# A change to a kernel

A Trainium2 kernel in raw Bass. Each change is traced through the code before it is run; then its result is given, and at the end why.

## The inputs

From the reference program:

~~~python
kernel_name = 'mk_flamingo_gated_d2_seqx_r4_80f387'
~~~

The reference program's inputs, by name, type and shape:

~~~text
x: float32 [8, 112, 512]
ctx_2048: float32 [8, 375, 512]
g_xattn: float32 [2]
g_ffn: float32 [2]
L0_xattn_decay: float32 []
L0_xattn_W_in: float32 [512, 512]
L0_xattn_b_in: float32 [512]
L0_xattn_W_out: float32 [512, 512]
L0_xattn_b_out: float32 [512]
L0_xattn_gamma: float32 [512]
L0_xattn_beta: float32 [512]
L0_ffn_router_w: float32 [32, 512]
L0_ffn_gate_w: float32 [32, 192, 512]
L0_ffn_up_w: float32 [32, 192, 512]
L0_ffn_down_w: float32 [32, 512, 192]
L1_xattn_W_fc: float32 [512, 512]
L1_xattn_b_fc: float32 [512]
L1_xattn_W_q: float32 [512, 512]
L1_xattn_b_q: float32 [512]
L1_xattn_W_k: float32 [512, 512]
L1_xattn_b_k: float32 [512]
L1_xattn_W_v: float32 [512, 512, 1, 1]
L1_xattn_b_v: float32 [512]
L1_ffn_w_router: float32 [2, 512]
L1_ffn_w_fc: float32 [2, 2048, 512]
L1_ffn_w_proj: float32 [2, 512, 2048]
~~~

## The kernel

This version passes the check below. Parts that the changes do not touch are left out, as marked.

~~~python
from contextlib import ExitStack
import numpy as np
import concourse.bass as bass
from concourse import mybir
F32 = mybir.dt.float32
BF16 = mybir.dt.bfloat16
I32 = mybir.dt.int32
U32 = mybir.dt.uint32
ACT = mybir.ActivationFunctionType
ALU = mybir.AluOpType
AX = mybir.AxisListType
B, S, T, D = 8, 112, 375, 512
N = B * S
P = 128
KD = D // P
E0, TOP, I0 = 32, 4, 192
E1, HID = 2, 2048
H, DG = 16, 32
TC = T // 3
UB = H // 2
GB = H // 4
EPS = 1e-5
SCALE = 1.0 / float(np.sqrt(DG))
NB0 = (N * TOP + E0 * (P - 1)) // P
NB0 += NB0 % 2
NP0 = NB0 // 2
NPL = E0 // 2
NB1 = (N + E1 * (P - 1)) // P
IH = I0 // 2
CH = 512
NCH = HID // CH
GU = KD * 2 * I0
# ... lines 33 to 35 left out
C_BIN, C_BFC, C_BQ, C_BK, C_GX, C_GF, C_DEC, C_PID = 0, 4, 8, 12, 16, 18, 20, 21
NCOL = 24
FILLS = (NB0 - E0) // 4 * 16
T_LAST, T_DONE = 62, 64
A_X = 0
A_K = A_X + B * D
A_V = A_K + B * KD * T
A_W = A_V + 3 * B * D
A_WFC, A_WQ, A_WK, A_WV = (A_W + i * KD * D for i in range(4))
A_SUP = A_WV + KD * D
A_C = A_SUP + KD * T
A_Z = A_C + 2 * KD * D
A_HT = A_Z + B * D
A_FREE = A_HT + KD * N
A_END = A_FREE + RW0
A_RING = [A_FREE, A_C, A_Z + 4 * D + 4 * I0 + 4 * P + 2 * D, A_V + 3 * (B - 2) * D]
A_CST = A_C + 3600
A_G0 = [a + i * D for a in (A_FREE, A_C) for i in range(4)]
A_BV = A_FREE + 4 * D
A_REF = A_WK
A_QT = A_C
A_CH = [A_W, A_K]
A_XT1 = A_K + RW1
A_Y1 = A_XT1 + NB1 * D
A_L1 = A_Y1 + NB1 * D
def build(nc, x_in, ctx_in, wfc_in, wq_in, wk_in, wv_in, win_in, wout_in, cols_in, gamma_in, beta_in,
          bout_in, bv_in, rw0_in, rw1_in, gu_in, dn_in, ch_in, ident_in, sel_in, iota_in, tri_in, ones_in, out):
    h0_dram = nc.dram_tensor("h0_rows", [N, D], F32, kind="Internal").ap()
    y0_dram = nc.dram_tensor("y0_slots", [NB0 * P, D], F32, kind="Internal").ap()
    h1_dram = nc.dram_tensor("h1_rows", [N, D], F32, kind="Internal").ap()
    y1_dram = nc.dram_tensor("y1_slots", [NB1 * P, D], F32, kind="Internal").ap()
    out_rows = out.rearrange("b s d -> s b d")
    with ExitStack() as ctx:
        def sb(name, shape, dt=F32):
            return ctx.enter_context(nc.sbuf_tensor(name, shape, dt))
        def sem(name):
            return ctx.enter_context(nc.semaphore(name))
        arena = sb("arena", [P, A_END])
        def at(off, words, parts=P):
            return arena[0:parts, off:off + words]
# ... lines 76 to 103 left out
        ident = sb("ident", [P, P])
# ... lines 105 to 110 left out
        veps = sb("veps", [S, B])
# ... lines 112 to 117 left out
        lidx = sb("lidx", [P, NB0 + 2], U32)
        slot_u = sb("slot_u", [S, B * TOP], U32)
        wt = sb("wt", [S, B * TOP])
        table = sb("table", [1, 96], I32)
        table2 = sb("table2", [1, 64], I32)
        idxb = sb("idxb", [P, 2], U32)
        nmx = sb("nmx", [S, 2, 2])
        psum_e = sb("psum_e", [S, 2, 4])
        rinv = sb("rinv", [S, 2, 4])
        ps = ctx.enter_context(nc.psum_tensor("ps", [P, 8, 512], F32))
        names = """ld_kv ld_wk ld_wv ld_ctx1 ld_ctx ld_x ld_sum ld_cst ld_small ld_bv gates_ready u_done kv_mm kv_ev
            ch_ready s1_mm s1_ready sum_mm sum_ready bc_mm y_added beta_ready bv_ready z_ready x_based veps_ready rstd_ready h_ready h_stored
            tr_mm tr_ev lg_mm lg_ev ediff_ready eexp_ready ready_m rank_mm ready_r list_mm list_ready dve_done
            pool_done w_ready x0_landed x1_landed t_mm t_ev u_mm silu_done h_mul h_mm h_ev d_mm y_ev y0_stored y1_stored
            w0_landed w1_landed w2_landed w3_landed gath0 gath1 gath2 gath3 gath4 gath5 gath6 gath7 comb_done
            ref_mm ref_ev rt_mm rt_add qk0_landed qk1_landed s_mm mx_ready e_done pt_mm pt_ev pv_mm o_ev f_mm o_done
            c0_landed c1_landed ln_done dve_seen t1_mm t1_ev u1_mm half_done l_done h1_mm h1_ev d1_mm y1_ev y1_done out_ready out_stored
            lidx_copied idx_seen zeros_ready bq_ready r0_landed r1_landed l1_idx pe_seen zero_ready filled summ_zeroed""".split()
        sems = {n: sem(n) for n in names}
        q = type("Sems", (), sems)
        block = ctx.enter_context(nc.Block())
        def dispatch_views(E, C, NB):
            pairs = B * C
            off = [A_Z]
            def take(words, parts=S):
                a = off[0]
                off[0] += words
                assert off[0] <= A_FREE
                return at(a, words, parts)
# ... lines 147 to 176 left out
        def pair(off, words, parts=P):
            return [at(off + i * words, words, parts) for i in range(2)]
# ... lines 179 to 186 left out
        A_AT = A_Z
# ... lines 188 to 190 left out
        A_VB = A_AT + 4 * T + 7 * S
        vb = [at(A_VB + i * 3 * D, 3 * D, TC).rearrange("p (c d) -> p c d", c=3) for i in range(2)]
        A_KB = A_VB + 6 * D
        kb = [at(A_KB + i * KD * T, KD * T).rearrange("p (k t) -> p k t", k=KD) for i in range(2)]
        A_QB = A_KB + 2 * KD * T
        qb = [at(A_QB + i * 2 * KD * S, 2 * KD * S).rearrange("p (k a s) -> p k a s", k=KD, a=2) for i in range(2)]
        assert A_QB + 4 * KD * S <= A_END
        refT = at(A_REF, KD * N).rearrange("p (k n) -> p k n", k=KD)
        qT = at(A_QT, KD * N).rearrange("p (k n) -> p k n", k=KD)
        xT1 = at(A_XT1, NB1 * D).rearrange("p (j k n) -> p j k n", j=NB1, k=KD)
        y1 = at(A_Y1, NB1 * D).rearrange("p (j d) -> p j d", j=NB1)
        hf = pair(A_L1, CH)
        lk = pair(A_L1 + 2 * CH, CH)
        aT = [a.rearrange("p (k n) -> p k n", k=KD) for a in pair(A_L1 + 4 * CH, CH)]
        xg1 = [at(A_L1 + 6 * CH + i * D, D) for i in range(2)]
        g1 = [at(A_RING[0] - 8 * D + i * D, D, S) for i in range(8)]
        assert A_L1 + 6 * CH + 2 * D <= A_W
        gx0, gx1, gf0, gf1 = (gates[0:S, i:i + 1] for i in range(4))
        def last_pair(eng):
            return eng.value_load(table[0:1, T_LAST:T_LAST + 1], min_val=NPL - 1, max_val=NP0 - 1)
        @block.sync
        def _(sp):
            def load(dst, src, s):
                sp.dma_start(dst, src).then_inc(s, 16)
            load(cols[:], cols_in, q.ld_kv)
            load(wfc, wfc_in.rearrange("p (k d) -> p k d", k=KD), q.ld_kv)
# ... lines 217 to 232 left out
            load(wq, wq_in.rearrange("p (k d) -> p k d", k=KD), q.ld_small)
            sp.wait_ge(q.zero_ready, 1)
            slots = y0_dram.rearrange("(j p) d -> p j d", p=P)
            zeros4 = zero_rows.rearrange("p (o d) -> p o d", o=1).to_broadcast([P, 4, D])
            for j in range(E0, NB0, 4):
                sp.dma_start(slots[:, j:j + 4], zeros4).then_inc(q.filled, 16)
            sp.wait_ge(q.sum_mm, 1)
            load(iota, iota_in[:, 0:P], q.ld_cst)
# ... lines 241 to 247 left out
            def load_expert(e, slot):
                dst = at(A_RING[slot], GU)
                sp.dma_start(dst, gu_in[bass.ds(e, 1)].rearrange("e p n -> (e p) n")).then_inc(landed[slot], 16)
                dst = at(A_RING[slot] + GU, 2 * D, IH)
                sp.dma_start(dst, dn_in[bass.ds(e, 1)].rearrange("e p n -> (e p) n")).then_inc(landed[slot], 16)
            load_expert(0, 0)
            load_expert(1, 1)
            load_expert(3, 3)
            sp.wait_ge(q.list_ready, 1)
            load_expert(2, 2)
            for e in range(NR0 - 1):
                sp.wait_ge(landed[e], 32)
                sp.sem_inc(q.w_ready, 1)
            def next_expert(e, slot, rounds):
                ahead = (slot + NR0 - 1) % NR0
                sp.wait_ge(landed[ahead], rounds)
                sp.sem_inc(q.w_ready, 1)
                done = sp.value_load(table[0:1, bass.ds(e + T_DONE, 1)], min_val=2, max_val=NB0 + 1)
                sp.wait_ge(q.d_mm, done)
                load_expert(e + NR0, slot)
# ... lines 268 to 270 left out
            for e in range((E0 - NR0) // NR0 * NR0, E0 - NR0):
                next_expert(e, e % NR0, 32 * ((e + NR0 - 1) // NR0 + 1))
            sp.wait_ge(landed[(E0 - 1) % NR0], 32 * ((E0 - 1) // NR0 + 1))
            sp.sem_inc(q.w_ready, 1)
            sp.wait_ge(q.d_mm, last_pair(sp) * 2 + 3)
            load(bv, bv_in, q.ld_bv)
            def load_chunk(c, slot, s):
                for a in range(4):
                    w = RW1 // 4
                    sp.dma_start(at(A_CH[slot] + a * w, w), ch_in[c, :, a * w:(a + 1) * w]).then_inc(s, 16)
            staged = (q.qk0_landed, q.qk1_landed)
            def stage_kv(b, par):
                s = staged[par]
                sp.dma_start(kb[par], ctxk[:, bass.ds(b, 1)].rearrange("p b k t -> p (b k) t")).then_inc(s, 16)
                sp.dma_start(vb[par], vals[:, bass.ds(b * 3, 3)]).then_inc(s, 16)
            def stage_q(b, par):
                s = staged[par]
                for h in range(4):
                    rows = slice(h * DG, (h + 1) * DG)
                    sp.dma_start(qb[par][rows, :, h % 2], qT[rows, :, bass.ds(b * S, S)]).then_inc(s, 16)
            sp.wait_ge(q.ref_mm, 8)
            sp.wait_ge(q.kv_ev, 11 * B)
            stage_kv(0, 0)
            stage_kv(1, 1)
            sp.wait_ge(q.ref_ev, 12)
            sp.wait_ge(q.zeros_ready, 1)
            stage_q(0, 0)
            stage_q(1, 1)
# ... lines 299 to 301 left out
            def store_normalized(b):
                sp.wait_ge(q.h_ready, b + (2 * B + 1))
                sp.dma_start(h1_dram[bass.ds(b * S, S), :], z1).then_inc(q.h_stored, 16)
            with sp.Fori(1, B // 2) as i:
                for par in range(2):
# ... lines 307 to 321 left out
            for j in range(NB1):
                sp.wait_ge(q.y1_ev, NB1 * (NCH - 1) + j + 1)
                sp.dma_start(y1_dram[j * P:(j + 1) * P, :], y1[:, j]).then_inc(q.y1_done, 16)
            for t in range(B):
                sp.wait_ge(q.out_ready, t + 1)
# ... lines 327 to 329 left out
        def _(pool):
            pool.memset(zero_rows, 0.0).then_inc(q.zero_ready, 1)
            pool.memset(summ, 0.0).then_inc(q.summ_zeroed, 1)
            pool.memset(mhalf[:], -0.5).then_inc(q.pool_done, 1)
            pool.wait_ge(q.pool_done, 1)
            def root(n):
                pool.wait_ge(q.veps_ready, n + 1)
                pool.tensor_tensor(rstd[:], veps[:], mhalf[:], ALU.pow).then_inc(q.rstd_ready, 1)
            root(0)
            pool.wait_ge(q.beta_ready, 1)
            for t in range(B):
                pool.tensor_tensor(x[:, t], x[:, t], beta, ALU.add).then_inc(q.x_based, 1)
            root(1)
            root(2)
            landed = (q.x0_landed, q.x1_landed)
            def token_column(j, par):
                pool.tensor_copy(idxb[:, par:par + 1], lidx[:, bass.ds(j, 1)]).then_inc(q.lidx_copied, 1)
            def gather(par, bufs, rows):
                pool.indirect_dma_start(out=bufs[par], out_offset=None, in_=rows,
                                        in_offset=bass.IndirectOffsetOnAxis(ap=idxb[:, par:par + 1], axis=0)
                                        ).then_inc(landed[par], 16)
            pool.wait_ge(q.list_ready, 1)
            pool.wait_ge(q.h_stored, 16 * B)
            for par in range(2):
                token_column(par, par)
                pool.wait_ge(q.lidx_copied, par + 1)
                gather(par, xg, h0_dram)
            def gather_pair(i):
                for par in range(2):
                    pool.wait_ge(q.t_mm, i * 2 + (par - 1))
                    token_column(i * 2 + par, par)
                    pool.wait_ge(q.lidx_copied, i * 2 + (par + 1))
                    pool.sem_inc(q.idx_seen, 1)
                    gather(par, xg, h0_dram)
# ... lines 364 to 375 left out
            for n in range(B * TOP):
                if n >= 8:
                    pool.wait_ge(q.comb_done, n - 7)
                pool.indirect_dma_start(out=g0[n % 8], out_offset=None, in_=y0_dram,
                                        in_offset=bass.IndirectOffsetOnAxis(ap=slot_u[:, n:n + 1], axis=0)
                                        ).then_inc(gath[n % 8], 16)
            root(3)
            pool.wait_ge(q.bv_ready, 1)
            for t in range(B):
                pool.tensor_tensor(x[:, t], x[:, t], bv, ALU.add).then_inc(q.x_based, 1)
            pool.wait_ge(q.x_based, 2 * B)
            pool.memset(at(A_QB, 4 * KD * S), 0.0).then_inc(q.zeros_ready, 1)
            with pool.Fori(0, B) as b:
                pool.wait_ge(q.veps_ready, b + 5)
                pool.tensor_tensor(rstd[:, 0:1], veps[:, 0:1], mhalf[:, 0:1], ALU.pow).then_inc(q.rstd_ready, 1)
            pool.wait_ge(q.list_ready, 2)
            pool.wait_ge(q.h_stored, 16 * 2 * B)
            for j in range(NB1):
                par = j % 2
                if j >= 2:
                    pool.wait_ge(q.t1_mm, j - 1)
                pool.tensor_copy(idxb[:, par:par + 1], lidx[:, j:j + 1]).then_inc(q.l1_idx, 1)
                pool.wait_ge(q.l1_idx, j + 1)
                pool.indirect_dma_start(out=xg1[par], out_offset=None, in_=h1_dram,
                                        in_offset=bass.IndirectOffsetOnAxis(ap=idxb[:, par:par + 1], axis=0)
                                        ).then_inc((q.r0_landed, q.r1_landed)[par], 16)
            pool.wait_ge(q.y1_done, 16 * NB1)
            for t in range(B):
                pool.indirect_dma_start(out=g1[t], out_offset=None, in_=y1_dram,
                                        in_offset=bass.IndirectOffsetOnAxis(ap=slot_u[:, t:t + 1], axis=0)
                                        ).then_inc(gath[t], 16)
        @block.scalar
        def _(act):
            act.wait_ge(q.ld_kv, 48)
            act.activation(gates[:, 4:5], cols[:, C_DEC:C_DEC + 1], ACT.Sigmoid).then_inc(q.gates_ready, 1)
# ... lines 411 to 434 left out
            d = disp0["m8"][:, :, 0:TOP]
            act.activation(wt[:].rearrange("p (b k) -> p b k", b=B), d, ACT.Exp).then_inc(q.eexp_ready, 1)
            kv(5)
            stored = (q.y0_stored, q.y1_stored)
            def silu(j, par):
                act.wait_ge(q.u_mm, j + 1)
                act.activation(sg[par], ps[:, 2 + par, 0:I0], ACT.Silu).then_inc(q.silu_done, 1)
            def y_out(j, par, i):
                act.wait_ge(q.d_mm, j + 2)
                if i is not None:
                    act.wait_ge(stored[par], i * 16)
                act.activation(yb[par], ps[:, 6 + par, :], ACT.Copy).then_inc(q.y_ev, 1)
                act.wait_ge(q.y_ev, j + 1)
                act.dma_start(y0_dram[bass.ds(j * P, P), :], yb[par]).then_inc(stored[par], 16)
            act.wait_ge(q.filled, FILLS)
            silu(0, 0)
            silu(1, 1)
# ... lines 452 to 454 left out
            def act_pair(i):
                for par in range(2):
                    silu(i * 2 + par, par)
                    y_out(i * 2 + (par - 2), par, i - 1)
# ... lines 459 to 466 left out
            with act.Fori(6, B) as b:
                kv(b)
            act.wait_ge(q.bq_ready, 1)
            for n in range(16):
                act.wait_ge(q.ref_mm, n + 1)
# ... lines 472 to 476 left out
            def exps(u, par, place):
                act.wait_ge(q.mx_ready, u + 1)
                for h in range(2):
                    ins = act.activation(prob[par][:, h], ps[0:S, 2 * par + h, 0:T], ACT.Exp,
                                         bias=nmx[:, par, h:h + 1],
                                         accum_out=psum_e[:, place // 2, place % 2 + 2 * h:place % 2 + 2 * h + 1])
                ins.then_inc(q.e_done, 1)
            def out_rows(u, grp, bank):
                act.wait_ge(q.pv_mm, u + 1)
                act.activation(oT, ps[:, bank, 0:S], ACT.Copy).then_inc(q.o_ev, 1)
            def exp_unit(u, n, grp, b=None):
                exps(u, n % 2, n % 4)
                if n % 2 == 0 and grp is not None:
                    out_rows(u - 1, grp, 6 + (n // 2 - 1) % 2)
                if n == 6 and b is not None:
                    turned_rows(b - 1, 7)
            def turned_rows(b, bank):
                act.wait_ge(q.tr_mm, b + (2 * B + 1))
                act.activation(hT1.rearrange("p k s -> p (k s)"), ps[:, bank, 0:KD * S], ACT.Copy).then_inc(q.tr_ev, 1)
# ... lines 496 to 503 left out
            act.activation(wt[:, 0:B], disp1["m8"][:, :, 0:1].rearrange("p b k -> p (b k)"), ACT.Exp
                           ).then_inc(q.eexp_ready, 1)
            def l1(c, j):
                s = c * NB1 + j
                act.wait_ge(q.u1_mm, s + 1)
                act.activation(hf[j % 2], ps[:, j % 2, :], ACT.Copy, scale=0.5).then_inc(q.half_done, 1)
            def l1_sq(s, par):
                act.wait_ge(q.h1_mm, s + 1)
                act.activation(aT[par].rearrange("p k n -> p (k n)"), ps[:, 2 + par, :], ACT.Square
                               ).then_inc(q.h1_ev, 1)
# ... lines 514 to 523 left out
        def _(pe):
# ... lines 525 to 570 left out
            def transposes(n, t):
                pe.wait_ge(q.h_ready, n * B + t + 1)
                for k in range(KD):
                    ins = pe.transpose(ps[:, 6 + t % 2, k * S:(k + 1) * S], z[:, t, k * P:(k + 1) * P], ident[0:S, 0:S])
                ins.then_inc(q.tr_mm, 1)
# ... lines 576 to 588 left out
            def ranks(n, v, E):
                pe.wait_ge(q.ready_m, n + 1)
                mm = v["m"].rearrange("p (b e) -> p b e", b=B)
                pe.matmul(ps[0:S, 6, 0:B * E], tri, v["m"], start=True, stop=False)
                for t in range(B - 1):
                    ins = pe.matmul(ps[0:S, 6, (t + 1) * E:B * E].rearrange("p (b e) -> p b e", e=E), ones_b[:, 0:S],
                                    mm[:, t:t + 1].to_broadcast([S, B - 1 - t, E]), start=False, stop=(t == B - 2))
                for t in range(B):
                    ins = pe.matmul(ps[:, 7, 0:E], ones_b, mm[:, t], start=(t == 0), stop=(t == B - 1))
                ins.then_inc(q.rank_mm, 1)
            def token_list(n, v, pairs, NB):
                pe.wait_ge(q.ready_r, n + 1)
                for c in range(pairs):
                    ins = pe.matmul(ps[:, 6, 0:2 * NB], v["rm"][:, c], v["q2"][:, c].rearrange("p a j -> p (a j)"),
                                    start=(c == 0), stop=(c == pairs - 1))
                ins.then_inc(q.list_mm, 1)
# ... lines 605 to 618 left out
            def blk_t(j, par, i):
                pe.wait_ge(landed[par], i * 16 + 16)
                if not isinstance(j, int) or j >= 2:
                    pe.wait_ge(q.t_ev, j - 1)
                for k in range(KD):
                    ins = pe.transpose(ps[:, par, k * P:(k + 1) * P], xg[par][:, k * P:(k + 1) * P], ident[:])
                ins.then_inc(q.t_mm, 1)
            pe.sem_inc(q.d_mm, 1)
            def blk_up(j, par, off):
                pe.wait_ge(q.t_ev, j + 1)
                if not isinstance(j, int) or j >= 2:
                    pe.wait_ge(q.h_mul, j - 1)
                for k in range(KD):
                    ins = pe.matmul(ps[:, 2 + par, 0:2 * I0], xT[par][:, k], ring[:, bass.ds(off + k * 2 * I0, 2 * I0)],
                                    start=(k == 0), stop=(k == KD - 1))
                ins.then_inc(q.u_mm, 1)
            def blk_h(j, par):
                pe.wait_ge(q.h_mul, j + 1)
                if not isinstance(j, int) or j >= 2:
                    pe.wait_ge(q.h_ev, j - 1)
                for k in range(2):
                    ins = pe.transpose(ps[0:IH, 4 + par, k * P:(k + 1) * P], hm[par][:, k * IH:(k + 1) * IH], ident[:])
                ins.then_inc(q.h_mm, 1)
            def blk_d(j, par, off, free=None):
                pe.wait_ge(q.h_ev, j + 1)
                if free is not None:
                    pe.wait_ge(q.y_ev, free)
                elif not isinstance(j, int) or j >= 2:
                    pe.wait_ge(q.y_ev, j - 1)
                for k in range(2):
                    ins = pe.matmul(ps[:, 6 + par, :], hmT[par][:, k], ring[0:IH, bass.ds(off + GU + k * D, D)],
                                    start=(k == 0), stop=(k == 1))
                ins.then_inc(q.d_mm, 1)
            def place(j):
                return pe.value_load(table2[0:1, bass.ds(j, 1)], min_val=min(A_RING), max_val=max(A_RING))
            def step(j, par, i, h=True, d=True):
                e = pe.value_load(table[0:1, bass.ds(j, 1)], min_val=0, max_val=E0 - 1)
                off = place(j)
                pe.wait_ge(q.w_ready, e + 1)
                blk_up(j, par, off)
                if h:
                    blk_h(j - 1, 1 - par)
                blk_t(j + 1, 1 - par, i + par)
                if d:
                    blk_d(j - 2, par, place(j - 2))
            pe.wait_ge(q.list_ready, 1)
            pe.wait_ge(q.kv_ev, 11 * 6)
            blk_t(0, 0, 0)
# ... lines 667 to 712 left out
            def scores(u, b2, par, n):
                if n == 0:
                    pe.wait_ge(landed_qk[par], b2 * 96 + 96)
                if not isinstance(u, int) or u >= 2:
                    pe.wait_ge(q.e_done, u - 1)
                for h in range(2):
                    g, rows = n // 2, slice(h * 2 * DG, (h + 1) * 2 * DG)
                    ins = pe.matmul(ps[0:S, 2 * (n % 2) + h, 0:T], qb[par][rows, g, n % 2], kb[par][rows, g],
                                    start=True, stop=True)
                ins.then_inc(q.s_mm, 1)
            def turn_probs(u, n):
                pe.wait_ge(q.e_done, u + 1)
                if not isinstance(u, int) or u >= 1:
                    pe.wait_ge(q.pt_ev, u)
                for i in range(6):
                    c, h = i // 2, i % 2
                    ins = pe.transpose(ps[0:TC, 4 + i // 3, (i % 3) * S:(i % 3 + 1) * S],
                                       prob[n % 2][:, h, c * TC:(c + 1) * TC], ident[0:S, 0:S])
                ins.then_inc(q.pt_mm, 1)
            def weigh(u, grp, par, n):
                pe.wait_ge(q.pt_ev, u + 1)
                if n % 2 == 0:
                    pe.wait_ge(q.o_done, grp + 1)
                bank = 6 + n // 2 % 2
                for h in range(2):
                    lo = (n % 2 + 2 * h) * DG
                    hd = n // 2 * 4 + n % 2 + 2 * h
                    for c in range(3):
                        ins = pe.matmul(ps[lo:lo + DG, bank, 0:S], vb[par][:, c, hd * DG:(hd + 1) * DG],
                                        pT[:, 2 * c + h], start=(c == 0), stop=(c == 2))
                ins.then_inc(q.pv_mm, 1)
            def turn_out(grp, n):
                pe.wait_ge(q.o_ev, grp + 1)
                pe.transpose(ps[0:S, 6 + n // 2 % 2, P:2 * P], oT, ident[:]).then_inc(q.f_mm, 1)
            def turn_rows(b):
                pe.wait_ge(q.h_ready, b + (2 * B + 1))
                for k in range(KD):
                    ins = pe.transpose(ps[:, 7, k * S:(k + 1) * S], z1[:, k * P:(k + 1) * P], ident[0:S, 0:S])
                ins.then_inc(q.tr_mm, 1)
            def router_rows(b):
                pe.wait_ge(q.tr_ev, b + (2 * B + 1))
                for k in range(KD):
                    ins = pe.matmul(ps[0:S, 6, 448:448 + E1], hT1[:, k], rw1[:, k * E1:(k + 1) * E1],
                                    start=(k == 0), stop=(k == KD - 1))
                ins.then_inc(q.lg_mm, 1)
# ... lines 758 to 788 left out
            with pe.Fori(1, B // 2 - 1) as i:
                att_pair(i)
            att_pair(B // 2 - 1, last=True)
            pe.wait_ge(q.o_done, GB * B + 2)
            turn_rows(B - 1)
            pe.wait_ge(q.lg_ev, 2 * B - 1)
            router_rows(B - 1)
            ranks(1, disp1, E1)
            token_list(1, disp1, B, NB1)
            for j in range(NB1):
                pe.wait_ge((q.r0_landed, q.r1_landed)[j % 2], 16 * (j // 2 + 1))
                if j >= 2:
                    pe.wait_ge(q.t1_ev, j - 1)
                if j == 0:
                    pe.wait_ge(q.list_ready, 2)
                for k in range(KD):
                    ins = pe.transpose(ps[:, 6 + j % 2, k * P:(k + 1) * P], xg1[j % 2][:, k * P:(k + 1) * P], ident[:])
                ins.then_inc(q.t1_mm, 1)
            pe.wait_ge(q.t1_ev, NB1)
            places = [pe.value_load(table[0:1, j:j + 1], min_val=0, max_val=E1 - 1) for j in range(NB1)]
            def up1(s, c, j):
                if j == 0:
                    pe.wait_ge(q.ch_ready, c + 1)
                if not isinstance(s, int) or s >= 2:
                    pe.wait_ge(q.l_done, s - 1)
                off = places[j] * (RW1 // E1) + chunk_base(c)
                for k in range(KD):
                    ins = pe.matmul(ps[:, j % 2, :], xT1[:, j, k], ring[:, bass.ds(off + k * CH, CH)],
                                    start=(k == 0), stop=(k == KD - 1))
                ins.then_inc(q.u1_mm, 1)
            def turn1(s, j):
                pe.wait_ge(q.l_done, s + 1)
                if not isinstance(s, int) or s >= 2:
                    pe.wait_ge(q.h1_ev, s - 1)
                for k in range(KD):
                    ins = pe.transpose(ps[:, 2 + j % 2, k * P:(k + 1) * P], lk[j % 2][:, k * P:(k + 1) * P], ident[:])
                ins.then_inc(q.h1_mm, 1)
            def down1(s, c, j):
                pe.wait_ge(q.h1_ev, s + 1)
                if not isinstance(s, int) or s >= 2:
                    pe.wait_ge(q.y1_ev, s - 1)
                off = places[j] * (RW1 // E1) + chunk_base(c) + KD * CH
                for k in range(KD):
                    ins = pe.matmul(ps[:, 4 + j % 2, :], aT[j % 2][:, k], ring[:, bass.ds(off + k * D, D)],
                                    start=(k == 0), stop=(k == KD - 1))
                ins.then_inc(q.d1_mm, 1)
            def chunk_base(c):
                return (c % 2) * (A_CH[1] - A_CH[0]) + A_CH[0]
            def chunk_steps(c, first=False):
                for j in range(NB1):
                    s = c * NB1 + j
                    up1(s, c, j)
                    if not first or j >= 1:
                        turn1(s - 1, (j - 1) % NB1)
                    if not first or j >= 2:
                        down1(s - 2, c if j >= 2 else c - 1, (j - 2) % NB1)
            chunk_steps(0, first=True)
            with pe.Fori(1, NCH) as c:
                chunk_steps(c)
            s = NCH * NB1
            turn1(s - 1, NB1 - 1)
            down1(s - 2, NCH - 1, NB1 - 2)
            down1(s - 1, NCH - 1, NB1 - 1)
        @block.vector
        def _(dve):
            count = [0]
            def chain(ins):
                count[0] += 1
                ins.then_inc(q.dve_done, 1)
                dve.wait_ge(q.dve_done, count[0])
            def layer_stats(rows):
                for t in range(B):
                    ins = dve.bn_stats(stats[:, t], rows[:, t])
                chain(ins)
                for t in range(B):
                    ins = dve.bn_aggr(mv[:, t], stats[:, t])
                chain(ins)
                dve.tensor_scalar(veps[:], mv[:, :, 1], EPS, None, ALU.add).then_inc(q.veps_ready, 1)
            def normalize(n, rows, s):
                dve.wait_ge(q.rstd_ready, n + 1)
                for t in range(B):
                    dve.tensor_scalar(z[:, t], rows[:, t], mv[:, t, 0:1], rstd[:, t:t + 1], ALU.subtract, ALU.mult
                                      ).then_inc(s, 1)
# ... lines 872 to 876 left out
            chain(dve.tensor_reduce(gates[:, 5:6], r_row, AX.X, ALU.add))
            dve.tensor_scalar(bq[:], cols[:, C_BQ:C_BQ + KD], SCALE, None, ALU.mult).then_inc(q.bq_ready, 1)
            chain(dve.tensor_scalar(bC[:], cols[:, C_BIN:C_BIN + KD], gates[:, 5:6], None, ALU.mult))
            def decayed(b):
                for k in range(KD):
                    n = b * KD + k
                    if n >= 2:
                        dve.wait_ge(q.u_done, n - 1)
                    dve.tensor_tensor_reduce(prod_rows[n % 2], ctxk[:, b, k], r_row, 1.0, 0.0, ALU.mult, ALU.add,
                                             uT[:, k, b:b + 1]).then_inc(q.u_done, 1)
# ... lines 887 to 902 left out
            dve.wait_ge(q.sum_mm, 1)
            dve.wait_ge(q.summ_zeroed, 1)
            dve.scalar_tensor_tensor(out=summ[0:B], in0=ps[0:B, 7, :], scalar=1.0 / T, in1=bout, op0=ALU.mult, op1=ALU.add
                                     ).then_inc(q.sum_ready, 1)
            for t in range(B):
                dve.wait_ge(q.bc_mm, t + 1)
                dve.wait_ge(q.z_ready, t + 1)
                dve.tensor_tensor(z[:, t], z[:, t], ps[0:S, 6 + t % 2, :], ALU.add).then_inc(q.y_added, 1)
            dve.wait_ge(q.y_added, B)
            layer_stats(z)
# ... lines 913 to 924 left out
            def turned(n, t):
                dve.wait_ge(q.tr_mm, n * B + t + 1)
                dve.tensor_copy(hT[:, :, t * S:(t + 1) * S],
                                ps[:, 6 + t % 2, 0:KD * S].rearrange("p (k s) -> p k s", k=KD)).then_inc(q.tr_ev, 1)
            def logits(n, m, E, lg):
                for t in range(B + 1):
                    if t < B:
                        turned(n, t)
                    if t >= 1:
                        u = t - 1
                        dve.wait_ge(q.lg_mm, m * B + u + 1)
                        dve.tensor_copy(lg[:, u], ps[0:S, 6 + u % 2, 448:448 + E]).then_inc(q.lg_ev, 1)
                dve.wait_ge(q.lg_ev, (m + 1) * B)
            def sort(n, v, E, C, NB):
                pairs = B * C
                oh = v["oh"].rearrange("p (c e) -> p c e", e=E)
                dve.wait_ge(q.rank_mm, n + 1)
                chain(dve.tensor_scalar(v["cnti"], ps[:, 7, 0:E], float(P - 1), None, ALU.add))
                chain(dve.memset(v["ones"], 1.0))
                chain(dve.tensor_scalar(v["cnti"], v["cnti"], 7, None, ALU.logical_shift_right))
                chain(dve.tensor_copy(v["nb"], v["cnti"]))
                if n == 0:
                    chain(dve.tensor_scalar(v["nb"], v["nb"], 1.0, None, ALU.max))
# ... lines 948 to 988 left out
                qf = v["qf"].rearrange("p (c o) -> p c o", o=1)
                io = iota[0:S].rearrange("p (o r) -> p o r", o=1)
                dve.tensor_tensor(v["rm"], io.to_broadcast([S, pairs, P]), rf.to_broadcast([S, pairs, P]), ALU.is_equal)
                chain(dve.tensor_tensor(v["qm"], io[:, :, 0:NB].to_broadcast([S, pairs, NB]),
                                        qf.to_broadcast([S, pairs, NB]), ALU.is_equal))
                tn = tile_no.rearrange("p (c o) -> p c o", o=1 if C == TOP else TOP)[:, :, 0:1]
                dve.tensor_tensor(v["q2"][:, :, 0], v["qm"], tn.to_broadcast([S, pairs, NB]), ALU.mult)
                dve.tensor_scalar(v["q2"][:, :, 1], v["qm"], cols[0:S, C_PID:C_PID + 1], None, ALU.mult
                                  ).then_inc(q.ready_r, 1)
                dve.wait_ge(q.list_mm, n + 1)
                chain(dve.tensor_scalar(v["la"], ps[:, 6, 0:NB], float(S), None, ALU.mult))
                dve.tensor_tensor(lidx[:, 0:NB], v["la"], ps[:, 6, NB:2 * NB], ALU.add).then_inc(q.list_ready, 1)
            dve.memset(lidx[:, NB0:NB0 + 2], 0)
            v = disp0
            dve.wait_ge(q.filled, FILLS)
            logits(0, 0, E0, lg0)
            dve.wait_ge(q.h_stored, 16 * B)
            for t in range(B):
                ins = dve.max(v["m8"][:, t], lg0[:, t])
# ... lines 1008 to 1015 left out
                              ALU.subtract).then_inc(q.ediff_ready, 1)
            dve.wait_ge(q.ld_cst, 64)
            oh = v["oh"].rearrange("p (c e) -> p c e", e=E0)
            chain(dve.tensor_tensor(oh, iota[0:S, 0:E0].rearrange("p (o e) -> p o e", o=1).to_broadcast([S, B * TOP, E0]),
                                    v["idf"].rearrange("p (c o) -> p c o", o=1).to_broadcast([S, B * TOP, E0]),
                                    ALU.is_equal))
            chain(dve.tensor_reduce(v["slot"].rearrange("p (b e) -> p b e", b=B),
                                    v["oh"].rearrange("p (b k e) -> p b e k", b=B, k=TOP), AX.X, ALU.add))
            dve.tensor_copy(v["m"], v["slot"]).then_inc(q.ready_m, 1)
            dve.wait_ge(q.eexp_ready, 1)
            wt3 = wt[:].rearrange("p (b k) -> p b k", b=B)
            chain(dve.tensor_reduce(veps[:], wt3, AX.X, ALU.add))
            chain(dve.reciprocal(veps[:], veps[:]))
            chain(dve.tensor_scalar(veps[:], veps[:], gf0, None, ALU.mult))
            chain(dve.tensor_tensor(wt3, wt3, veps[:].rearrange("p (b o) -> p b o", o=1).to_broadcast([S, B, TOP]),
                                    ALU.mult))
            sort(0, v, E0, TOP, NB0)
            def t_ev(j, par):
                dve.wait_ge(q.t_mm, j + 1)
                dve.tensor_copy(xT[par].rearrange("p k n -> p (k n)"), ps[:, par, :]).then_inc(q.t_ev, 1)
            def mul(j, par):
                dve.wait_ge(q.silu_done, j + 1)
                dve.tensor_tensor(hm[par], sg[par], ps[:, 2 + par, I0:2 * I0], ALU.mult).then_inc(q.h_mul, 1)
            def h_ev(j, par):
                dve.wait_ge(q.h_mm, j + 1)
                dve.tensor_copy(hmT[par].rearrange("p k n -> p (k n)"), ps[0:IH, 4 + par, 0:2 * P]).then_inc(q.h_ev, 1)
# ... lines 1042 to 1047 left out
            def dve_pair(i):
                for par in range(2):
                    j = i * 2 + par
                    h_ev(j - 1, 1 - par)
                    mul(j, par)
                    t_ev(j + 1, 1 - par)
# ... lines 1054 to 1061 left out
            for k in range(B * TOP):
                t = k // TOP
                dve.wait_ge(gath[k % 8], 16 * (k // 8 + 1))
                if k % TOP:
                    dve.wait_ge(q.comb_done, k)
                dve.scalar_tensor_tensor(out=x[:, t], in0=g0[k % 8], scalar=wt[:, k:k + 1], in1=x[:, t],
                                         op0=ALU.mult, op1=ALU.add).then_inc(q.comb_done, 1)
            dve.wait_ge(q.comb_done, B * TOP)
            layer_stats(x)
            dve.wait_ge(q.rstd_ready, 4)
# ... lines 1072 to 1079 left out
            for t in range(B):
                dve.wait_ge(q.rt_mm, t + 1)
                dve.scalar_tensor_tensor(out=x[:, t], in0=ps[0:S, 4 + t % 2, :], scalar=gx1, in1=x[:, t],
                                         op0=ALU.mult, op1=ALU.add).then_inc(q.rt_add, 1)
            dve.wait_ge(q.rt_add, B)
            base = count[0]
            def row_max(u, par):
                dve.wait_ge(q.s_mm, u + 1)
                dve.tensor_reduce(nmx[:, par], ps[0:S, 2 * par:2 * par + 2, 0:T], AX.X, ALU.max, negate=True
                                  ).then_inc(q.mx_ready, 1)
            def probs_out(u):
                dve.wait_ge(q.pt_mm, u + 1)
                dve.tensor_copy(pT.rearrange("p (a i) s -> p a (i s)", a=2), ps[0:TC, 4:6, 0:3 * S]
                                ).then_inc(q.pt_ev, 1)
            def out_add(grp, b, m):
                par = m // 2 % 2
                dve.reciprocal(rinv[:, par], psum_e[:, par]).then_inc(q.dve_done, 1)
                dve.wait_ge(q.dve_done, grp + (base + 1))
                dve.wait_ge(q.f_mm, grp + 1)
                for h in range(4):
                    lo = (m // 2 * 4 + h) * DG
                    xs = x[:, bass.ds(b, 1), lo:lo + DG].rearrange("p b d -> p (b d)")
                    ins = dve.scalar_tensor_tensor(out=xs, in0=ps[0:S, 6 + par, P + h * DG:P + (h + 1) * DG],
                                                   scalar=rinv[:, par, h:h + 1], in1=xs, op0=ALU.mult, op1=ALU.add)
                ins.then_inc(q.o_done, 1)
            def row_stats(b):
                dve.wait_ge(q.o_done, b * GB + (GB + 2))
                xb = x[:, bass.ds(b, 1)].rearrange("p b d -> p (b d)")
                dve.bn_stats(stats[:, 0], xb).then_inc(q.ln_done, 1)
            def row_var(b):
                dve.wait_ge(q.ln_done, b * 2 + 1)
                dve.sem_inc(q.dve_seen, 1)
                dve.bn_aggr(mv[:, 0], stats[:, 0]).then_inc(q.ln_done, 1)
                dve.wait_ge(q.ln_done, b * 2 + 2)
                dve.tensor_scalar(veps[:, 0:1], mv[:, 0, 1:2], EPS, None, ALU.add).then_inc(q.veps_ready, 1)
            def row_norm(b):
                dve.wait_ge(q.rstd_ready, b + 5)
                dve.wait_ge(q.h_stored, b * 16 + 16 * B)
                dve.wait_ge(q.tr_mm, b + 2 * B)
                xb = x[:, bass.ds(b, 1)].rearrange("p b d -> p (b d)")
                dve.tensor_scalar(z1, xb, mv[:, 0, 0:1], rstd[:, 0:1], ALU.subtract, ALU.mult).then_inc(q.h_ready, 1)
            def row_logits(b):
                dve.wait_ge(q.lg_mm, b + (B + 1))
                dve.tensor_copy(lg1[:, bass.ds(b, 1)].rearrange("p b e -> p (b e)"), ps[0:S, 6, 448:448 + E1]
                                ).then_inc(q.lg_ev, 1)
            def att_batch(b, last=False, route=True):
                steps = {0: row_stats, 1: row_var, 3: row_norm, 7: row_logits} if route else {}
                for m in range(UB):
                    u = b * UB + m
                    if not (last and m >= UB - 2):
                        row_max(u + 2, m % 2)
                    if not (last and m == UB - 1):
                        probs_out(u + 1)
                    if m in steps:
                        steps[m](b - 1)
                    if m % 2:
                        out_add(b * GB + m // 2, b, m)
# ... lines 1137 to 1156 left out
            chain(dve.tensor_scalar(v["rf"], v["sk"], -1.0, None, ALU.mult))
            m8 = v["m8"][:, :, 0:1]
            dve.tensor_tensor(m8, diff, v["rf"].rearrange("p (b o) -> p b o", o=1), ALU.min).then_inc(q.ediff_ready, 1)
            dve.wait_ge(q.eexp_ready, 2)
            w1 = wt[:, 0:B]
            chain(dve.tensor_scalar(w1, w1, 1.0, None, ALU.add))
            chain(dve.reciprocal(w1, w1))
            chain(dve.tensor_scalar(w1, w1, gf1, None, ALU.mult))
            sort(1, v, E1, 1, NB1)
            for j in range(NB1):
                dve.wait_ge(q.t1_mm, j + 1)
                dve.tensor_copy(xT1[:, j].rearrange("p k n -> p (k n)"), ps[:, 6 + j % 2, :]).then_inc(q.t1_ev, 1)
            def leak(s, par):
                dve.wait_ge(q.half_done, s + 1)
                dve.tensor_tensor(lk[par], hf[par], ps[:, par, :], ALU.max).then_inc(q.l_done, 1)
            def y_acc(s, j, first):
                dve.wait_ge(q.d1_mm, s + 1)
                if first:
                    dve.tensor_copy(y1[:, j], ps[:, 4 + j % 2, :]).then_inc(q.y1_ev, 1)
                else:
                    dve.tensor_tensor(y1[:, j], y1[:, j], ps[:, 4 + j % 2, :], ALU.add).then_inc(q.y1_ev, 1)
            for j in range(NB1):
                leak(j, j % 2)
                if j >= 2:
                    y_acc(j - 2, j - 2, True)
            for j in range(NB1):
                leak(NB1 + j, j % 2)
                y_acc(NB1 + j - 2, (j - 2) % NB1, j < 2)
            with dve.Fori(2, NCH) as c:
                for j in range(NB1):
                    leak(c * NB1 + j, j % 2)
                    y_acc(c * NB1 + (j - 2), (j - 2) % NB1, False)
            y_acc(NCH * NB1 - 2, NB1 - 2, False)
            y_acc(NCH * NB1 - 1, NB1 - 1, False)
            for t in range(B):
                dve.wait_ge(gath[t], 16 * (B * TOP // 8 + 1))
                dve.scalar_tensor_tensor(out=x[:, t], in0=g1[t], scalar=wt[:, t:t + 1], in1=x[:, t],
                                         op0=ALU.mult, op1=ALU.add).then_inc(q.out_ready, 1)
def kernel(x, ctx_2048, g_xattn, g_ffn, L0_xattn_decay, L0_xattn_W_in, L0_xattn_b_in, L0_xattn_W_out,
           L0_xattn_b_out, L0_xattn_gamma, L0_xattn_beta, L0_ffn_router_w, L0_ffn_gate_w, L0_ffn_up_w,
           L0_ffn_down_w, L1_xattn_W_fc, L1_xattn_b_fc, L1_xattn_W_q, L1_xattn_b_q, L1_xattn_W_k, L1_xattn_b_k,
           L1_xattn_W_v, L1_xattn_b_v, L1_ffn_w_router, L1_ffn_w_fc, L1_ffn_w_proj):
    import ml_dtypes
    from concourse import bacc
    from concourse.bass_utils import run_bass_kernel_spmd
    def split_rows(a):
        k = a.shape[0] // P
        return a.reshape(k, P, -1).transpose(1, 0, 2).reshape(P, -1)
    def across(a, parts):
        return np.broadcast_to(np.asarray(a).reshape(1, -1), (parts, np.asarray(a).size))
    f = {n: np.asarray(a) for n, a in dict(
        x=x, ctx=ctx_2048, win=L0_xattn_W_in, wout=L0_xattn_W_out, wfc=L1_xattn_W_fc, wq=L1_xattn_W_q,
        wk=L1_xattn_W_k, wv=np.asarray(L1_xattn_W_v).reshape(D, D), r0=L0_ffn_router_w, r1=L1_ffn_w_router,
        gate=L0_ffn_gate_w, up=L0_ffn_up_w, down=L0_ffn_down_w, fc=L1_ffn_w_fc, proj=L1_ffn_w_proj).items()}
    cols = np.zeros((P, NCOL), np.float32)
    for at, b in ((C_BIN, L0_xattn_b_in), (C_BFC, L1_xattn_b_fc), (C_BQ, L1_xattn_b_q), (C_BK, L1_xattn_b_k)):
        cols[:, at:at + KD] = np.asarray(b).reshape(KD, P).T
    cols[:, C_GX:C_GX + 2] = across(g_xattn, P)
    cols[:, C_GF:C_GF + 2] = across(g_ffn, P)
    cols[:, C_DEC:C_DEC + 1] = across(L0_xattn_decay, P)
    cols[:, C_PID] = np.arange(P)
    gu = np.concatenate([f["gate"], f["up"]], axis=1)
    gu = gu.transpose(0, 2, 1).reshape(E0, KD, P, 2 * I0).transpose(0, 2, 1, 3).reshape(E0, P, GU)
    dn = f["down"].transpose(0, 2, 1).reshape(E0, 2, IH, D).transpose(0, 2, 1, 3).reshape(E0, IH, 2 * D)
    fc = f["fc"].reshape(E1, NCH, CH, KD, P).transpose(1, 4, 0, 3, 2).reshape(NCH, P, E1, KD * CH)
    pj = f["proj"].reshape(E1, D, NCH, CH // P, P).transpose(2, 4, 0, 3, 1).reshape(NCH, P, E1, KD * CH)
    ch = np.concatenate([fc, pj], axis=3).reshape(NCH, P, RW1)
    sel = np.zeros((P, B, S), np.float32)
    sel[np.arange(B), np.arange(B)] = 1
    iota = np.zeros((P, P + B * TOP), np.float32)
    iota[:, :P] = np.arange(P)
    iota[:, P:] = np.repeat(np.arange(B), TOP)
    arrays = dict(
        x=f["x"].transpose(1, 0, 2).reshape(S, B * D),
        ctx=f["ctx"][:, ::-1].transpose(0, 2, 1).reshape(B, KD, P, T).transpose(0, 2, 1, 3).reshape(B, P, KD * T),
        wfc=split_rows(f["wfc"].T), wq=split_rows(f["wq"].T), wk=split_rows(f["wk"].T), wv=split_rows(f["wv"].T),
        win=split_rows(f["win"].T), wout=split_rows(f["wout"].T), cols=cols,
        gamma=across(L0_xattn_gamma, S), beta=across(L0_xattn_beta, S), bout=across(L0_xattn_b_out, B),
        bv=across(L1_xattn_b_v, S), rw0=split_rows(f["r0"].T), rw1=split_rows(f["r1"].T), gu=gu, dn=dn, ch=ch,
        ident=np.eye(P, dtype=np.float32), sel=sel.reshape(P, B * S), iota=iota,
        tri=np.triu(np.ones((S, S)), 1).astype(ml_dtypes.bfloat16), ones=np.ones((S, P), ml_dtypes.bfloat16))
    nc = bacc.Bacc("TRN2", target_bir_lowering=False, num_devices=1)
    arrays = {"in_" + n: np.ascontiguousarray(a) for n, a in arrays.items()}
    args = [nc.dram_tensor(n, a.shape, mybir.dt.from_np(a.dtype), kind="ExternalInput").ap()
            for n, a in arrays.items()]
    out = nc.dram_tensor("out", (B, S, D), F32, kind="ExternalOutput").ap()
    build(nc, *args, out)
    r = run_bass_kernel_spmd(nc, [arrays], core_ids=[0])
    return r.results[0]["out"]
~~~

## The check

Each version is built for the chip and then run in the instruction-level simulator with its race detector on. The run must end, and the outputs must be finite and agree with the reference within bounds. A version can fail by a data race, a semaphore race, a deadlock, NaN or inf, wrong values, a read of memory that it has not written, or a refusal by the build. The simulator fills memory that was never written with NaN and refuses most reads of bytes that still belong to an earlier tile.

## Change 1, to the kernel above

~~~diff
--- before.py
+++ after.py
@@ -132,7 +132,7 @@
             w0_landed w1_landed w2_landed w3_landed gath0 gath1 gath2 gath3 gath4 gath5 gath6 gath7 comb_done
             ref_mm ref_ev rt_mm rt_add qk0_landed qk1_landed s_mm mx_ready e_done pt_mm pt_ev pv_mm o_ev f_mm o_done
             c0_landed c1_landed ln_done dve_seen t1_mm t1_ev u1_mm half_done l_done h1_mm h1_ev d1_mm y1_ev y1_done out_ready out_stored
-            lidx_copied idx_seen zeros_ready bq_ready r0_landed r1_landed l1_idx pe_seen zero_ready filled summ_zeroed""".split()
+            lidx_copied idx_seen zeros_ready bq_ready r0_landed r1_landed pe_seen zero_ready filled summ_zeroed""".split()
         sems = {n: sem(n) for n in names}
         q = type("Sems", (), sems)
         block = ctx.enter_context(nc.Block())
@@ -202,9 +202,9 @@
         hf = pair(A_L1, CH)
         lk = pair(A_L1 + 2 * CH, CH)
         aT = [a.rearrange("p (k n) -> p k n", k=KD) for a in pair(A_L1 + 4 * CH, CH)]
-        xg1 = [at(A_L1 + 6 * CH + i * D, D) for i in range(2)]
+        xg1 = [y1[:, j] for j in range(NB1)]
         g1 = [at(A_RING[0] - 8 * D + i * D, D, S) for i in range(8)]
-        assert A_L1 + 6 * CH + 2 * D <= A_W
+        assert A_L1 + 6 * CH <= A_W
         gx0, gx1, gf0, gf1 = (gates[0:S, i:i + 1] for i in range(4))
         def last_pair(eng):
             return eng.value_load(table[0:1, T_LAST:T_LAST + 1], min_val=NPL - 1, max_val=NP0 - 1)
@@ -391,14 +391,9 @@
             pool.wait_ge(q.list_ready, 2)
             pool.wait_ge(q.h_stored, 16 * 2 * B)
             for j in range(NB1):
-                par = j % 2
-                if j >= 2:
-                    pool.wait_ge(q.t1_mm, j - 1)
-                pool.tensor_copy(idxb[:, par:par + 1], lidx[:, j:j + 1]).then_inc(q.l1_idx, 1)
-                pool.wait_ge(q.l1_idx, j + 1)
-                pool.indirect_dma_start(out=xg1[par], out_offset=None, in_=h1_dram,
-                                        in_offset=bass.IndirectOffsetOnAxis(ap=idxb[:, par:par + 1], axis=0)
-                                        ).then_inc((q.r0_landed, q.r1_landed)[par], 16)
+                pool.indirect_dma_start(out=xg1[j], out_offset=None, in_=h1_dram,
+                                        in_offset=bass.IndirectOffsetOnAxis(ap=lidx[:, j:j + 1], axis=0)
+                                        ).then_inc((q.r0_landed, q.r1_landed)[j % 2], 16)
             pool.wait_ge(q.y1_done, 16 * NB1)
             for t in range(B):
                 pool.indirect_dma_start(out=g1[t], out_offset=None, in_=y1_dram,
@@ -795,17 +790,15 @@
             router_rows(B - 1)
             ranks(1, disp1, E1)
             token_list(1, disp1, B, NB1)
-            for j in range(NB1):
+            pe.wait_ge(q.list_ready, 2)
+            def block_rows(j):
                 pe.wait_ge((q.r0_landed, q.r1_landed)[j % 2], 16 * (j // 2 + 1))
                 if j >= 2:
                     pe.wait_ge(q.t1_ev, j - 1)
-                if j == 0:
-                    pe.wait_ge(q.list_ready, 2)
                 for k in range(KD):
-                    ins = pe.transpose(ps[:, 6 + j % 2, k * P:(k + 1) * P], xg1[j % 2][:, k * P:(k + 1) * P], ident[:])
+                    ins = pe.transpose(ps[:, 6 + j % 2, k * P:(k + 1) * P], xg1[j][:, k * P:(k + 1) * P], ident[:])
                 ins.then_inc(q.t1_mm, 1)
-            pe.wait_ge(q.t1_ev, NB1)
-            places = [pe.value_load(table[0:1, j:j + 1], min_val=0, max_val=E1 - 1) for j in range(NB1)]
+            places = []
             def up1(s, c, j):
                 if j == 0:
                     pe.wait_ge(q.ch_ready, c + 1)
@@ -837,11 +830,18 @@
             def chunk_steps(c, first=False):
                 for j in range(NB1):
                     s = c * NB1 + j
+                    if first:
+                        pe.wait_ge(q.t1_ev, j + 1)
+                        places.append(pe.value_load(table[0:1, j:j + 1], min_val=0, max_val=E1 - 1))
                     up1(s, c, j)
+                    if first and j + 2 < NB1:
+                        block_rows(j + 2)
                     if not first or j >= 1:
                         turn1(s - 1, (j - 1) % NB1)
                     if not first or j >= 2:
                         down1(s - 2, c if j >= 2 else c - 1, (j - 2) % NB1)
+            block_rows(0)
+            block_rows(1)
             chunk_steps(0, first=True)
             with pe.Fori(1, NCH) as c:
                 chunk_steps(c)
@@ -1163,7 +1163,7 @@
             chain(dve.reciprocal(w1, w1))
             chain(dve.tensor_scalar(w1, w1, gf1, None, ALU.mult))
             sort(1, v, E1, 1, NB1)
-            for j in range(NB1):
+            def rows_out(j):
                 dve.wait_ge(q.t1_mm, j + 1)
                 dve.tensor_copy(xT1[:, j].rearrange("p k n -> p (k n)"), ps[:, 6 + j % 2, :]).then_inc(q.t1_ev, 1)
             def leak(s, par):
@@ -1175,7 +1175,11 @@
                     dve.tensor_copy(y1[:, j], ps[:, 4 + j % 2, :]).then_inc(q.y1_ev, 1)
                 else:
                     dve.tensor_tensor(y1[:, j], y1[:, j], ps[:, 4 + j % 2, :], ALU.add).then_inc(q.y1_ev, 1)
+            rows_out(0)
+            rows_out(1)
             for j in range(NB1):
+                if j + 2 < NB1:
+                    rows_out(j + 2)
                 leak(j, j % 2)
                 if j >= 2:
                     y_acc(j - 2, j - 2, True)
~~~

### Trace

1. The hunks, in order.
   - Semaphore `l1_idx` is removed.
   - `xg1` changes from two buffers at `A_L1 + 6*CH` to eight, aliased onto `y1[:, j]`. The assert shrinks.
   - Pool: the index copy, its waits and the `t1_mm` throttle go. Eight gathers use `lidx[:, j:j+1]` directly, still counting on `r0_landed`/`r1_landed` by parity.
   - PE: the transpose loop becomes `block_rows(j)` on banks 6 and 7. `list_ready` is waited on first. `places` is filled one at a time.
   - `chunk_steps(0)` interleaves `t1_ev` waits, `value_load`, `up1` and `block_rows(j + 2)`.
   - DVE: the copy loop becomes `rows_out(j)`, two ahead of `leak(j)`.

2. Constants. N = 896, and NB1 = (896 + 254)//128 = 8. NCH = 4. The host array `ch` is reshaped to 2*(2048+2048) = 8192 words per row, so RW1 = 8192. With A_K as origin: A_V = 12000, A_XT1 = 8192, A_Y1 = 12288, A_L1 = 16384, A_W = 24288. The new assert asks 16384 + 3072 = 19456 <= 24288, which holds. No space grows.

3. Does the earlier content of `y1` collide with the gathers? Words 12288..16384 hold `vals` of the first batches and lie beyond chunk slot 1 (0..8192) and `xT1` (8192..12288). The readers of `vals` are the `stage_kv` DMAs, whose completion PE awaits through `landed_qk` before scores. Pool's `pool.wait_ge(q.list_ready, 2)` follows DVE's attention and routing work. `att_pair` is partly left out, but the printed chain orders the staged reads before this wait. `g1` sits just under A_FREE, elsewhere. Closed.

4. Is `lidx[:, j:j+1]` a legal offset operand with written bytes? It is U32 over 128 partitions, the same kind of operand as `slot_u[:, n:n+1]` in another gather. The final `tensor_tensor(lidx[:, 0:NB], ...)` writes columns 0..7 and increments `list_ready` itself. Pool waits for 2. Nothing printed writes `lidx` later. `l1_idx` has no user left in the printed lines, and `idxb` still serves layer 0. Closed.

5. Does a y accumulation overwrite rows before they are transposed? `y_acc(0)` waits `d1_mm >= 1`. PE issued `block_rows(0)` before `down1(0)`, and DVE had already waited `t1_mm >= 1` in `rows_out(0)`. For j = 5, `y_acc(5)` runs in DVE trip 7, after `rows_out(5)` in trip 3 has waited `t1_mm >= 6`. For j = 7, `rows_out(7)` is in trip 5, and `y_acc(7)` falls in the following chunk. The `t1_mm` wait closes this.

6. Do the interleaved orders deadlock?
   - Start: PE runs `block_rows(0)` and `(1)`. DVE copies both, so `t1_ev` = 2.
   - Trip 0: PE waits `t1_ev >= 1`, does `up1(0)`, then `block_rows(2)` with `t1_ev >= 1`. DVE `rows_out(2)` needs `t1_mm` 3, which does not depend on `leak(0)`.
   - Trip 1: `up1(1)`, `block_rows(3)`, then `turn1(0)` needs `l_done` 1. DVE reaches `leak(0)` after `rows_out(2)`.
   - Trip 4: `t1_ev >= 5` comes from `rows_out(4)` in DVE trip 2. `up1(4)` needs `l_done >= 3`, from `leak(2)`, also in that trip. `down1(2)` needs `y1_ev >= 1`, from `y_acc(0)` there too.
   - Trips 6 and 7 issue no block; `t1_ev >= 8` comes from DVE trip 5, whose `t1_mm >= 8` is met by PE trip 5.
   Part of the scalar order is left out, but the u1, h1 and d1 sequences keep their relative order on PE. No cycle is seen.

7. PSUM banks. `block_rows(0)` overwrites bank 6 after `pe.wait_ge(q.list_ready, 2)`, which follows DVE's reads of the list in bank 6; the counts in bank 7 are read by an early chained instruction of `sort`. `block_rows(2)` on bank 6 waits `t1_ev >= 1`, the copy of block 0. `block_rows(7)` waits `t1_ev >= 6`, the copy of block 5. The MLP uses banks 0..5. No engine pair shares a bank unordered here.

8. `places`: each `value_load` follows `t1_ev >= j + 1`, from DVE after its `sort(1)`. The table write is in left-out lines. All eight values exist before `Fori(1, NCH)`, as before. Nothing printed turns this into a failure.

9. Can one landing wait be met by a different gather's increments? The old Pool code waited `pool.wait_ge(q.t1_mm, j - 1)` before gather j. Gather 2 therefore started only once block 0 was transposed, hence landed. At most one gather per landing semaphore was in flight. That wait is gone. Pool now issues gathers 0..7 with nothing between them: `r0_landed` receives 16 from each of gathers 0, 2, 4 and 6, and `r1_landed` from 1, 3, 5 and 7.

10. PE waits are partial: `pe.wait_ge((q.r0_landed, q.r1_landed)[j % 2], 16 * (j // 2 + 1))`, that is 16, 32, 48, 64. The Trainium skill, on DMA, says a gather's 16 is made of separate +1 posts by SDMA engines that finish independently, and two in-flight DMAs sharing a semaphore can fill each other's count. For example, 15 posts from gather 0 plus 1 from gather 2 satisfy `>= 16` while part of block 0 has not landed. Queue order on Pool is no substitute, since the skill denies completion order across engines.

11. Does another line restore the order? `block_rows(0)` has only `list_ready` and this landing wait before its transposes. `t1_ev` throttles only PE, never Pool. Separate `xg1[j]` buffers remove buffer reuse but not the shared count. Only the wait for 64 on each semaphore is exact, since it needs all four gathers. The waits of 16, 32 and 48 stay ambiguous. By contrast, the layer 0 combine gathers guard reuse of `gath[n % 8]` with `comb_done`, and the stores on `y1_done` are awaited at their total.

12. Consequence. The first ambiguous wait is PE's `r0_landed >= 16`, with gather 2's increments unordered against it. The stale read of `xg1[0]` is the data side of the same fault, possible only under some timings; the unordered increment exists on every schedule. Aliasing, banks, index operand and pipeline order hold. The forecast is a semaphore race on `r0_landed`/`r1_landed`, ranked ahead of any data race or wrong value.

Verdict before the run: it fails with a semaphore race (chance of passing: 7 in 100).

### Result

The version failed with a semaphore race.

~~~text
SemaphoreRace: PE (I-4245) waits for semaphore $204 r0_landed >= 16, which can be met by Pool (I-775) (incremented it to 16) and also by Pool (I-793) (incremented it to 64): on hardware the wait may pass after either.
~~~

## Trying a fix

Steps 9 to 11 found this fault. PE (I-4245) is the block 0 wait, `r0_landed >= 16`; Pool (I-775) and Pool (I-793) are gathers 0 and 6, the first and fourth on $204. One cure is to give each gather in flight its own semaphore; the idle `gath0` to `gath7` supply eight.

~~~diff
--- before.py
+++ after.py
@@ -394,5 +394,5 @@
                 pool.indirect_dma_start(out=xg1[j], out_offset=None, in_=h1_dram,
                                         in_offset=bass.IndirectOffsetOnAxis(ap=lidx[:, j:j + 1], axis=0)
-                                        ).then_inc((q.r0_landed, q.r1_landed)[j % 2], 16)
+                                        ).then_inc(gath[j], 16)
             pool.wait_ge(q.y1_done, 16 * NB1)
             for t in range(B):
@@ -793,5 +793,6 @@
             pe.wait_ge(q.list_ready, 2)
             def block_rows(j):
-                pe.wait_ge((q.r0_landed, q.r1_landed)[j % 2], 16 * (j // 2 + 1))
+                pe.wait_ge((q.gath0, q.gath1, q.gath2, q.gath3, q.gath4, q.gath5, q.gath6, q.gath7)[j],
+                           16 * (B * TOP // 8 + 1))
                 if j >= 2:
                     pe.wait_ge(q.t1_ev, j - 1)
@@ -1194,5 +1195,5 @@
             y_acc(NCH * NB1 - 1, NB1 - 1, False)
             for t in range(B):
-                dve.wait_ge(gath[t], 16 * (B * TOP // 8 + 1))
+                dve.wait_ge(gath[t], 16 * (B * TOP // 8 + 2))
                 dve.scalar_tensor_tensor(out=x[:, t], in0=g1[t], scalar=wt[:, t:t + 1], in1=x[:, t],
                                          op0=ALU.mult, op1=ALU.add).then_inc(q.out_ready, 1)
~~~

Layer 0 leaves each `gath` at 64, and DVE sees that before `list_ready` reaches 2. The row gather then brings it to 80, which PE awaits, and the final gather to 96, which DVE awaits. Pool issues the final gather after `y1_done`, hence after PE's wait. The risk is a left-out use of `gath` that shifts these totals, or a hidden fault in the aliased `y1`; the old final target of 80 speaks against the first. Chance of passing: 89 in 100.

The patched version passed the check.

The pass confirms that the patch cures the fault: each row gather has its own counter, awaited at 80, and the later `g1` gather is awaited at 96. The patched version was not run on a chip. All eight gathers may still overlap and nothing of the change is given up. No printed line uses `r0_landed` or `r1_landed` any more, though both names stay declared. No run tested the three edits apart, so the move to 96 rests on the count of six gathers per counter.

## Why change 1 failed

The deciding rule comes from the Trainium skill's DMA page: a DMA's 16 is made of separate +1 posts from engines that finish independently, so two DMAs in flight on one semaphore can fill each other's count. Before the change, `pool.wait_ge(q.t1_mm, j - 1)` held gather j until block j - 2 was transposed, which kept one gather per counter in flight. A chip would be exposed too: PE could transpose rows of `xg1[0]` that have not landed (not run).

The trace in hindsight. The forecast was right. Steps 9 and 10 decided it, and they hold. Step 10 took gather 2 as the example rival, while the increment to 64 belongs to gather 6 by the order of issue; both are unordered with the wait. The patched version keeps the `y1` aliasing, the direct `lidx` operand and the PE and DVE interleaving, and it passed, so the run agrees with what steps 3 to 8 concluded. Steps 3, 6 and 8 rested partly on left-out lines. The trace named no second fault beyond the stale read of `xg1[0]`, the data side of this one, and none showed once the counters were separate.

To carry over. When a change gives each DMA its own buffer and drops the wait that throttled issue, check whether the completion semaphores are still shared: a partial count on a semaphore with several DMAs in flight does not identify which one landed.
